# A change to a kernel

A Trainium2 kernel in Tile. Each change is traced through the code before it is run; then its result is given, and at the end why.

## The inputs

From the reference program:

~~~python
kernel_name = 'mk_adj_preln_d4_adj_64_1405c8'
~~~

The reference program's inputs, by name, type and shape:

~~~text
x: float32 [8, 2048, 64]
adj: float32 [2048, 2048]
L0_gnn_embedding: float32 [2048, 16]
L0_gnn_weight: float32 [16, 3, 64, 64]
L0_gnn_bias: float32 [16, 64]
L1_gnn_intervention_value: float32 [1, 64]
L1_gnn_W1: float32 [64, 128]
L1_gnn_b1: float32 [64]
L1_gnn_W2: float32 [64, 64]
L1_gnn_b2: float32 [64]
L2_gnn_w_nl: float32 [64, 2]
L2_gnn_b_nl: float32 [64]
L2_gnn_w_out: float32 [64, 64]
L2_gnn_b_out: float32 [64]
L3_gnn_a: float32 [128, 1]
~~~

## The kernel

This version passes the check below. Parts that the changes do not touch are left out, as marked.

~~~python
from contextlib import ExitStack, nullcontext
import concourse.bass as bass
import concourse.tile as tile
from concourse import mybir
from concourse.masks import make_identity
from concourse._compat import with_exitstack
F32 = mybir.dt.float32
F32R = mybir.dt.float32r
BF16 = mybir.dt.bfloat16
I32 = mybir.dt.int32
U8 = mybir.dt.uint8
U16 = mybir.dt.uint16
# ... lines 13 to 20 left out
def kernel_body(tc: tile.TileContext, *args):
    nc = tc.nc
    with tc.tile_pool(name="flagp", bufs=1) as flagp:
        flag = flagp.tile([1, 1], I32, name="flag")
        last = uniform_path(tc, flag, *args)
        with tc.issue_after(last.ins):
# ... lines 27 to 32 stand in the diff
    tc: tile.TileContext,
    flag: bass.AP,
    x: bass.AP,
    adj: bass.AP,
    embedding: bass.AP,
    weight: bass.AP,
# ... lines 39 to 42 left out
    w2: bass.AP,
    b2: bass.AP,
    w_nl: bass.AP,
    b_nl: bass.AP,
    w_out: bass.AP,
    b_out: bass.AP,
# ... lines 49 to 55 stand in the diff
    NCH = N // P
    NB = N // 512
    D, K = weight.shape[0], weight.shape[1]
    DG = 512 // C
    G2 = 2 * NCH
    dram = ctx.enter_context(tc.tile_pool(name="dram", bufs=1, space=bass.MemoryType.DRAM))
    pro, prx = ExitStack(), ExitStack()
    psums = [pro.enter_context(tc.tile_pool(name="psump", bufs=1, space=bass.MemoryType.PSUM))]
# ... lines 64 to 66 left out
    work = ctx.enter_context(tc.tile_pool(name="work", bufs=2))
# ... lines 68 to 76 left out
    xs = [dram.tile([P, NCH, 2 * C], F32, name=f"xs{p}") for p in range(NP)]
    hs = [dram.tile([P, NCH, 2 * C], F32, name=f"hs{p}") for p in range(NP)]
    crowD = dram.tile([1, N], F32, name="crowD")
    biasD = dram.tile([P, NCH, C], F32, name="biasD")
# ... lines 81 to 83 left out
    wgD = dram.tile([P, D, 2 * P], F32, name="wgD")
# ... lines 85 to 88 left out
    def bank(tag, name):
        return psums[-1].tile([P, 512], F32, tag=tag, name=name)
    def keep_warm(tag, times):
        warm = bank(tag, "warm")
        for _ in range(times):
            nc.tensor.matmul(warm[:, :P], ones, ones, start=True, stop=True)
    def block(tag, name, bufs):
        return work.tile([P, 4, 2 * C], F32, tag=tag, name=name, bufs=bufs)
    ident = consts.tile([P, P], F32, name="ident")
    nc.gpsimd.memset(ident, 0.0)
    order = [nc.gpsimd.affine_select(
        out=ident, in_=ident, compare_op=ALU.not_equal, fill=1.0, base=0,
# ... lines 101 to 106 left out
    def part(nb):
        return slice(4 * nb, 4 * nb + 4)
# ... lines 109 to 114 left out
    def nodes(acc):
        return acc.rearrange("p j f -> p (j f)").rearrange("p (e j c) -> p j e c", e=2, c=C)
    def load_x(layer, p, nb, queue=nc.sync):
        acc = block("acc", f"acc_{layer}_{p}_{nb}", 2)
        fill_x(acc, layer, p, nb, queue)
        return acc
    def fill_x(acc, layer, p, nb, queue=nc.sync):
        if layer == 0:
            return queue.dma_start(runs(acc), runs_of(x, p, nb))
# ... lines 124 to 130 stand in the diff
    def store_planes(h, layer, p, nb):
        pl = bits(block("sq", f"pl_{layer}_{p}_{nb}", 1).rearrange("p t f -> p (t f)"))
        hv = bits(h.rearrange("p t f -> p (t f)")).rearrange("p (q s) -> p s q", s=2)
        pl = pl.rearrange("p (s q) -> p s q", s=2)
        for s in range(2):
            nc.scalar.copy(pl[:, s], hv[:, s])
        nc.gpsimd.dma_start(hp[layer][p][nb].rearrange("s p q -> p s q"), pl)
    splits = []
    def split_next():
        if splits:
            splits.pop(0)()
    def load_planes(layer, p, nb, pool):
        t = pool.tile([P, 512], F32, tag="hb", name=f"pt_{layer}_{p}_{nb}", bufs=hbufs[-1])
        pt = bits(t).rearrange("f (s n) -> f s n", s=2)
        for s in range(2):
            nc.sync.dma_start(
                pt[:, s],
                hp[layer][p][nb, s].rearrange("p (t f) -> (p t) f", t=4),
                transpose=True,
            )
        return pt
# ... lines 152 to 157 left out
    def load_crow(nb, name, tag="crow"):
        t = work.tile([P, 512], F32, tag=tag, name=f"crow_{name}", bufs=2)
        nc.sync.dma_start(t, crowD[:, nb * 512:(nb + 1) * 512].to_broadcast([P, 512]))
        return t
# ... lines 162 to 171 left out
    def norm_stages(xt, name, done, out_):
# ... lines 173 to 175 left out
        nc.vector.tensor_reduce(each(mean), nodes(xt), axis=AX.X, op=ALU.add)
        for e in range(2):
            firsts.append(nc.vector.scalar_tensor_tensor(
                split(z)[:, :, e], each(mean)[:, :, e, None].to_broadcast([P, 4, C]), -1.0 / C,
                nodes(xt)[:, :, e], op0=ALU.mult, op1=ALU.add
# ... lines 181 to 190 left out
        powers.append(nc.gpsimd.tensor_tensor(rstd, var, mhalf, op=ALU.pow))
        yield
        h = z if out_ is None else out_
        scales.append(nc.vector.scalar_tensor_tensor(
            groups(h), g, 0.0, rstd[:, :, None].to_broadcast([P, 8, C]), op0=ALU.max, op1=ALU.mult
        ))
        done(h)
        yield
    def norm_relu(xt, name, done, out_=None):
        n = norm_stages(xt, name, done, out_)
        next(n)
        pending.append([n, 2])
    def go_on():
        with tc.issue_after(ahead.pop().ins) if ahead else nullcontext():
            for e in list(pending):
                next(e[0])
                e[1] -= 1
                if e[1] == 0:
                    pending.remove(e)
        if lastp:
            split_next()
        ahead.clear()
        if later:
            later.pop(0)()
    def all_done():
        while pending:
            go_on()
    copies, joined = [], []
    lastp = []
    hbufs = [2]
    def halves(src, name, pool=None, later=None):
        pool, bufs = (mids[-1], 6) if pool is None else (pool, 4)
# ... lines 223 to 230 left out
    def scaled(ps, out, crow):
        crow, to = (a.rearrange("p (t q) -> p t q", t=4) for a in (crow, out))
        ahead.append(nc.vector.tensor_tensor(
            to, ps.rearrange("p (q t) -> p t q", t=4), crow, op=ALU.mult
# ... lines 235 to 237 left out
    def product(hl, nb, name, out, crow, fill={}, tag="mm"):
        ps = bank(tag, f"bv_{name}")
        chunks(ps, hl, nb, range(NCH), fill)
        return scaled(ps, out, crow)
    def chunks(ps, hl, nb, ms, fill={}):
        for m in ms:
            for i in range(2):
                nc.tensor.matmul(
                    ps, hl[m // 4][i][:, m % 4, :], bt(m)[:, nb * 512:(nb + 1) * 512],
                    start=(m == 0 and i == 0), stop=(m == NCH - 1 and i == 1),
                )
            if m in fill:
                fill[m]()
    def transposed(src, name):
        pt = psums[-1].tile([P, 4, P], F32, tag="tr", name=f"pt_{name}")
# ... lines 253 to 259 left out
    l0 = ExitStack()
    l0t = ctx.enter_context(tc.tile_pool(name="l0t", bufs=1))
    def term(k, name):
        if k == 1:
            return l0t.tile([P, 512], F32, tag="t1", name=name, bufs=4)
        return l0f.tile([P, 512], F32, tag="tf", name=name, bufs=3)
# ... lines 266 to 272 stand in the diff
                also(z)
            stored.append(
                (nc.gpsimd if xt is None else nc.scalar).dma_start(hs[p][:, part(nb), :], z)
# ... lines 276 to 298 stand in the diff
        if p == 1:
            t = term(1, nm).rearrange("p (j f) -> p j f", j=4)
        else:
            t = block("acc" if nb < 2 else "crow", nm, 2)
        loads.append(fill_x(t, 0, p, nb, queue))
        x01.append(t)
# ... lines 305 to 307 left out
    def load_dg(q):
        loads.append(nc.gpsimd.dma_start(dg[q], bass.AP(
# ... lines 310 to 318 left out
    def load_adj(m):
        loads.append(nc.gpsimd.dma_start(bt(m), rows_of(adj, m)))
    def pool_loads(behind, what):
        order.append(behind)
        for f, i in what:
            with tc.issue_after(order[-1].ins):
                f(i)
            order.append(loads[-1])
    def behind_a(f, made):
        with tc.issue_after(chain_a[-1].ins) if chain_a else nullcontext():
            f()
        chain_a.append(made[-1])
    def sign(m):
        def half(hf):
            part_ = slice(hf * (N // 2), (hf + 1) * (N // 2))
            signs.append(nc.scalar.activation(bt(m)[:, part_], btf(m)[:, part_], AF.Sign))
        for hf in range(2):
            behind_a(lambda: half(hf), signs)
    crows = []
    def make_crow(nb):
        pg = transposed(lambda t: cols[:, 4 * nb + t, :].to_broadcast([P, P]), f"c_{nb}")
        tag = "crow" if nb < 2 else "acc"
        crow = work.tile([P, 512], F32, tag=tag, name=f"crow_{nb}", bufs=2)
        nc.vector.tensor_copy(
            crow.rearrange("p (t q) -> p t q", t=4),
            pg.rearrange("p t n -> p (t n)").rearrange("p (q t) -> p t q", t=4),
        )
        nc.gpsimd.dma_start(crowD[:, nb * 512:(nb + 1) * 512], crow[0:1, :])
        crows.append(crow)
# ... lines 348 to 352 left out
    def load_emb(_):
        loads.append(nc.gpsimd.dma_start(
# ... lines 355 to 357 left out
    def load_bias(_):
        loads.append(nc.gpsimd.dma_start(bias8, bass.AP(
            tensor=bias.tensor, offset=bias.offset, ap=[[0, P // D], [C, D], [1, C]]
        )))
    def make_mask():
        nc.gpsimd.memset(mask, 1.0)
        for base, step, sign_ in ((0, -D, 1), (D - 1, D, -1)):
            last = nc.gpsimd.affine_select(
                out=mask[:, :, 0], in_=mask[:, :, 0], compare_op=ALU.is_ge, fill=0.0,
# ... lines 367 to 369 left out
    def turn_emb(last):
        pe = bank("tr", "pe")
        with tc.issue_after(last.ins):
# ... lines 373 to 378 left out
    def bias_products(last):
        for g in range(2):
            pb = bank("tr", f"pb_{g}")
            with tc.issue_after(last.ins):
                nc.tensor.matmul(pb, eT[:, g * P:(g + 1) * P], bd, start=True, stop=True)
            chain_v.append(nc.vector.tensor_copy(bnb[g], pb))
            nc.gpsimd.dma_start(
                biasD[:, 8 * g:8 * g + 8, :], bnb[g].rearrange("p (j c) -> p j c", c=C)
# ... lines 387 to 393 left out
    def behind_v(f):
        with tc.issue_after(chain_v[-1].ins) if chain_v else nullcontext():
            f()
    def low():
        behind_v(rests.pop(0))
        chain_v.append(lows[-1])
    norms = []
    def stage(k, i):
        p, nb = norm_order[k]
        if i == 0:
            norms.append(norm_0(
# ... lines 405 to 408 left out
                x01[k],
# ... lines 410 to 432 left out
    for _ in range(2):
# ... lines 434 to 438 left out
    with tc.issue_after(order[-1].ins):
# ... lines 440 to 461 left out
    with tc.issue_after(order[-1].ins):
        pool_loads(powers[1], plan[1])
    for m in range(NCH):
# ... lines 465 to 469 left out
        if m % 2 and m < 12:
# ... lines 471 to 473 left out
            if k == 6:
                with tc.issue_after(order[-1].ins):
                    order.append(nc.gpsimd.tensor_tensor(
                        bd.rearrange("p (j c) -> p j c", c=C), bias8.to_broadcast([P, 8, C]),
                        mask.to_broadcast([P, 8, C]), op=ALU.mult,
# ... lines 479 to 487 left out
        if m > 0:
            with tc.issue_after(last.ins):
                last = step(1, m - 1, banks[1])
        if m > 13:
            with tc.issue_after(last.ins):
                for nb in (0, 1) if m == 14 else (2, 3):
                    make_crow(nb)
    with tc.issue_after(last.ins):
        step(1, NCH - 1, banks[1])
    t1T, hl1 = [], []
    for nb in range(NB):
        t1T.append(scaled(banks[0][nb], term(1, f"t1T_0_0_{nb}"), crows[nb]))
        store_t(1, 0, nb, t1T[nb])
    def to_TD(ps, nb):
        tx = work.tile([P, 512], F32, tag="z", name=f"t1T_0_1_{nb}a", bufs=3)
        scaled(ps, tx, crows[nb])
        store_t(1, 1, nb, tx)
    def go_back(nb):
        hl1.append(back(t1T[nb], 0, nb))
    go_back(0)
    for nb in range(3):
        to_TD(banks[1][nb], nb)
    nm = "0_1_3a"
    tx = work.tile([P, 512], F32, tag="z", name=f"t1T_{nm}", bufs=3)
# ... lines 512 to 526 left out
    psums.append(tip.enter_context(tc.tile_pool(
        name="psumt", bufs=2, space=bass.MemoryType.PSUM, reuse_waits="tile"
# ... lines 529 to 531 left out
    l0q = l0r.enter_context(tc.tile_pool(name="l0q", bufs=1, side="right"))
    wgs = l0q.tile([P, D, 2 * P], F32, name="wgs")
# ... lines 534 to 539 left out
    def col(src, width, name, t=None):
        t = consts.tile([P, width], F32, name=name) if t is None else t
        for hf in range(2):
            nc.sync.dma_start(t[hf * C:(hf + 1) * C, :], src)
        return t
    b2r = consts.tile([P, C], F32, name="b2r")
    nc.sync.dma_start(b2r, b2[None, :].to_broadcast([P, C]))
    b1c = consts.tile([P, 1], F32, name="b1c")
    b1s = consts.tile([P, 1], F32, name="b1s")
    def make_weights():
# ... lines 550 to 556 left out
        for i, w in enumerate((w1[:, :C], w1[:, C:], w2, w_out)):
            for hf in range(2):
                hs_ = slice(hf * C, (hf + 1) * C)
                nc.sync.dma_start(raw[hs_, i, hs_], w)
        yield
        tr, pr = (block("z", f"wz{i}", 3) for i in (1, 2))
        nc.vector.tensor_copy(tr, transposed(lambda t: raw[:, t, :], "wT"))
        nc.vector.tensor_copy(w1e, tr[:, 1])
        ps = psums[-1].tile([P, 4, P], F32, tag="tr", name="wP")
        b2b, bnb = b2c.to_broadcast([P, P]), bnl.to_broadcast([P, P])
# ... lines 567 to 584 left out
    def feat(i, name):
        if i == 0:
            return term(1, name)
        return lastp[0].tile([P, 512], F32, tag="fm", name=name, bufs=4)
    two = (slice(0, C), slice(C, P))
    mapped = []
    def back_two(fTs, wmat, name):
        ps = psums[-1].tile([P, 2, 512], F32, tag="big", name=f"bn_{name}")
        for i, fT in enumerate(fTs):
            for t in range(4):
                for hf in range(2):
                    for bb in range(2):
                        at = t * P + hf * C
                        mapped.append(nc.tensor.matmul(
                            ps[two[hf], bb, (4 * i + t) * C:(4 * i + t + 1) * C],
                            fT[two[bb], at:at + C], wmat[two[bb], two[bb]],
# ... lines 601 to 603 left out
    def back_whole(fT, wmat, name):
        ps = bank("mm", f"bn_{name}").rearrange("p (t f) -> p t f", t=4)
# ... lines 606 to 610 left out
    relus, turned = [], {}
    def begin_next(n, q):
        if n >= len(items):
            return
        layer, p = items[n]
        nm = f"{layer}_{p}_{q}"
        hl, gT = ops.setdefault(n, ([], []))
        if layer == 2:
            hl.append(halves(load_h(p, q, nm, lastp[0]), nm))
            return
        pt = turned.pop(q) if q in turned else load_planes(1, p, q, lastp[0])
        with tc.issue_after(relus[-1].ins) if relus else nullcontext():
            gT.append(join_planes(pt, feat(0, f"gT_{nm}")))
        if q == 0:
            nc.scalar.copy(gT[0][:, 0:1], ivt)
    def first_operand(q):
        hl, gT = ops[0]
        hl.append(halves(back_whole(gT[q], w1e, f"u_{q}"), f"u_{q}"))
    def halve_two(n, q):
        if n < NP:
            hl, gT = ops[n]
            ps = back_two(gT[q:q + 2], w1e, f"u_{n}_{q}")
            for i in range(2):
                hl.append(halves(ps[:, 4 * i:4 * i + 4], f"u_{n}_{q + i}"))
    def rows4(r, times=4):
        return r.rearrange("p (b c) -> p b c", b=2)[:, None].to_broadcast([P, times, 2, C])
    def store_h(z, p, nb):
        nc.gpsimd.dma_start(hs[p][:, part(nb), :], z)
    def keep(p, nb, acc, name, more, store=store_h):
        norm_relu(acc, name, lambda z: store(z, p, nb))
        nc.gpsimd.tensor_tensor(nodes(acc), nodes(acc), more, op=ALU.add)
        kept.append(nc.gpsimd.dma_start(xs[p][:, part(nb), :], acc))
    t0s = []
    def restage(p, q):
        h = block("z", f"h_{p}_{q}", 3)
        nc.sync.dma_start(h, hs[p][:, part(q), :])
        t0s.append((h, p, q))
    def turn_t0():
        if t0s:
            h, p, nb = t0s.pop(0)
            t0T = to_feat(h, term(0, f"t0T_{p}_{nb}"), f"t0_{p}_{nb}")
            store_t(0, p, nb, t0T)
    rows_ = [consts.tile([P, 1], F32, name=f"rows_{hf}") for hf in range(2)]
    def make_emb(nb):
        if nb == 0:
            for hf in range(2):
                nc.vector.tensor_reduce(
                    rows_[hf], ident.rearrange("p (r h d) -> p h r d", h=2, d=D)[:, hf],
                    axis=AX.XY, op=ALU.add,
                )
        e4 = term(0, f"e4_{nb}").rearrange("p (t r d) -> p t r d", t=4, r=8)
        for r in range(8):
            nc.gpsimd.tensor_copy(e4[:, :, r], emb[:, part(nb), :])
        et = term(0, f"et_{nb}").rearrange("p (t n) -> p t n", t=4)
        pt = transposed(lambda t: e4[:, t].rearrange("p r d -> p (r d)"), f"e_{nb}")
        nc.scalar.copy(et, pt)
        nc.sync.dma_start(embD[:, part(nb), :P], et)
        e2 = term(0, f"e2_{nb}")[:, :4 * C].rearrange("p (t j n) -> p (t j) n", t=4, j=4)
        ev = et.rearrange("p t (j h n) -> p h (t j) n", j=4, h=2)
        nc.vector.tensor_scalar(e2, ev[:, 0], rows_[0], None, op0=ALU.mult)
        nc.vector.scalar_tensor_tensor(e2, ev[:, 1], rows_[1], e2, op0=ALU.mult, op1=ALU.add)
        nc.sync.dma_start(embD[:, part(nb), P:], e2.rearrange("p (t j) n -> p t (j n)", t=4))
    def make_wg(hf):
        ih = slice(hf * (C // 2), (hf + 1) * (C // 2))
        def raw(k, up=0):
            t = term(0, f"wr_{hf}_{k}_{up}")
            nc.gpsimd.memset(t, 0.0)
            for r in range(4):
                nc.sync.dma_start(
                    t[32 * r + D * up:32 * r + D * up + D, :].rearrange("d (i o) -> d i o", o=D),
                    weight[:, k, ih, D * r:D * r + D],
                )
            return t.rearrange("d (i o) -> d o i", o=D)
        def to(k):
            return wgs[:, :, k * C + hf * (C // 2):k * C + (hf + 1) * (C // 2)]
        w0_, w2_, w1_ = raw(0), raw(2), raw(1)
        nc.vector.tensor_tensor(to(0), w0_, w2_, op=ALU.subtract)
        nc.vector.tensor_scalar(to(2), w2_, 2.0, None, op0=ALU.mult)
        nc.vector.tensor_copy(to(1), w1_)
        nc.vector.tensor_scalar(to(3), raw(2, 1), 2.0, None, op0=ALU.mult)
        if hf:
            nc.sync.dma_start(wgD, wgs)
# ... lines 693 to 706 stand in the diff
            nc.sync.dma_start(
# ... lines 708 to 722 stand in the diff
        nxt, srcs, t1T = [], {}, []
# ... lines 724 to 747 stand in the diff
            def turn(q, tiles, p):
                return lambda: nxt.append(back(tiles[q], p, q))
            if own and nb > 0:
                fill[8] = turn(nb - 1, t1T, p)
            elif after and not own:
# ... lines 753 to 765 stand in the diff
                t1T.append(t)
            go_on()
            go_on()
            if i < NCH:
                nc.gpsimd.dma_start(rows_of(MD, i), btf(i))
        if own:
            def late(nxt=nxt, t1T=t1T, p=p):
                nxt.append(back(t1T[3], p, 3))
        if after:
            hl = nxt
    all_done()
    tip.close()
    psums.pop()
    pgs, pls = ExitStack(), ExitStack()
    psg = pgs.enter_context(tc.tile_pool(
        name="psumg", bufs=2, space=bass.MemoryType.PSUM, reuse_waits="tile"
    ))
# ... lines 783 to 794 stand in the diff
            for nb, ps in enumerate(lasts):
                multiply(
                    ps, hl[m // 4][i][:, m % 4, :], bt(m)[:, (nb + 1) * 512:(nb + 2) * 512],
                    start=(m == order_l[0] and i == 0), stop=(m == order_l[-1] and i == 1),
                )
# ... lines 800 to 803 left out
    rights.pop().close()
    wps = ExitStack()
    wp = wps.enter_context(tc.tile_pool(name="wp", bufs=1, side="right", reuse_waits="tile"))
    wg = wp.tile([P, D, 2 * P], F32, name="wg")
# ... lines 808 to 817 left out
    def load_group(g):
        cs = slice(g * P, (g + 1) * P)
        nc.sync.dma_start(tts[g % 2], TD[:, :2, :, cs].rearrange("b k i n -> (k i) b n"))
        for hf in range(2):
            nc.sync.dma_start(t2s[g % 2][two[hf]], TD[:, 2, :, cs].rearrange("b i n -> i b n"))
    gens, moved, pys = [], {}, []
    def gen_tile(g, i, h):
        pool = psg if not pys or len(gens) % 3 < 2 else psums[-1]
        tag = "gen" if pool is psg else "genx"
        gens.append(pool.tile([P, 2, 512], F32, tag=tag, name=f"gen_{g}_{i}_{h}"))
        return gens[-1]
    def make_w(g, i):
        e = es_[g]
        ps = [gen_tile(g, i, h) for h in range(2)]
        if i < 4:
            w, per, at = w1s[g % 2], 4, 4 * i
            wide, row, cols_ = P, e[:, :P], slice(0, P)
        else:
            w, per, at = w2, 8, 8 * (i - 4)
            wide, row, cols_ = C, e[:, P:], slice(P, 2 * P)
        for o in range(per):
            for r in range(4):
                rs = slice(32 * r, 32 * r + 32)
                multiply(
                    ps[r // 2][:, r % 2, o * wide:(o + 1) * wide],
                    wg[rs, at + o, cols_], row[rs, :], start=True, stop=True,
                )
        for h in range(2):
            to = w.rearrange("p n (r o) -> p r n o", r=4)[:, 2 * h:2 * h + 2, :, at:at + per]
            src = ps[h].rearrange("p r (o n) -> p r n o", o=per)
            moved[h] = (nc.vector.tensor_copy, nc.scalar.copy)[h](to, src)
# ... lines 849 to 855 left out
    for nb in range(1, NB):
        t = scaled(lasts[nb - 1], term(1, f"t2T_0_3_{nb}c"), crow_l[nb - 1])
# ... lines 858 to 861 left out
    mids.pop()
    hbufs.append(1)
    typs = ExitStack()
    typ = typs.enter_context(tc.tile_pool(name="typ", bufs=1, reuse_waits="tile"))
    pys.append(ExitStack())
    psums.append(pys[0].enter_context(tc.tile_pool(
        name="psumy", bufs=1, space=bass.MemoryType.PSUM, reuse_waits="tile"
    )))
# ... lines 870 to 896 stand in the diff
                )
            if T == 1:
                nb, t = divmod(g, 4)
# ... lines 900 to 921 stand in the diff
            if g:
                load_e(g + 1)
# ... lines 924 to 935 stand in the diff
    l0.close()
    pys.pop().close()
    psums.pop()
    pgs.close()
    adjr = ctx.enter_context(tc.tile_pool(name="adjr", bufs=1, side="right", reuse_waits="tile"))
# ... lines 941 to 943 left out
    psums.append(ctx.enter_context(tc.tile_pool(
        name="psum", bufs=2, space=bass.MemoryType.PSUM, reuse_waits="tile"
    )))
    mids.append(ctx.enter_context(tc.tile_pool(name="hlq", bufs=1, reuse_waits="tile")))
# ... lines 948 to 951 left out
    lastp.append(ctx.enter_context(tc.tile_pool(name="lastp", bufs=1)))
    last_z = []
    x1_add(last_z.append)
    all_done()
    while splits:
        split_next()
# ... lines 958 to 960 left out
    bad = lastp[0].tile([P, NCH, NB], F32, name="bad")
    tested = []
    def test_load():
# ... lines 964 to 967 left out
        st = lastp[0].tile([P, 512], F32, name="st", bufs=3)
        nc.sync.dma_start(st, adj[rows, part_])
        mt = lastp[0].tile([P, 512], BF16, name="mt", bufs=3)
        nc.sync.dma_start(mt, MD[part_, rows], transpose=True)
        tested.append((st, mt))
    def test(k):
        i, q = divmod(k, NB)
        st, mt = tested[k]
        junk = lastp[0].tile([P, 512], U8, name="junk")
# ... lines 977 to 981 left out
    def test_end():
        for op, lim in ((ALU.is_gt, THRESHOLD), (ALU.is_lt, 0.0)):
            w = lastp[0].tile([P, NCH, 1], F32, name="w", bufs=2)
            nc.vector.tensor_scalar(w, cols, lim, None, op0=op)
            nc.vector.tensor_tensor(bad[:, :, 0:1], bad[:, :, 0:1], w, op=ALU.add)
        tot = lastp[0].tile([P, 1], F32, name="tot")
# ... lines 988 to 992 left out
    def step1(n, p, st, hl, gT):
        last = st == 2
        nm = f"1_{p}_{st}"
        g_new, hl_new, crow_of = [], [], {}
        def map_two(nb):
            ph = [bank("tr", f"ph_{nm}_{nb}_{bb}") for bb in range(2)]
            w = w1v2 if st else w1vT
            for i in range(2):
                for bb in range(2):
                    nc.tensor.matmul(
                        ph[bb][two[bb ^ i], :], w[two[bb], two[bb]], gT[nb + i][two[bb], :],
                        start=True, stop=True,
                    )
            for i in range(2):
                for bb in range(2):
                    nc.scalar.copy(gT[nb + i][two[bb], :], ph[bb][two[bb ^ i], :])
        def maps_two(nb):
            return back_two(g_new[nb:nb + 2], w2T if last else w1e2, f"{nm}_{nb}")
        def finish_two(nb, ps):
            if not last:
                nc.vector.tensor_tensor(ps, ps, rows4(r1e, 8), op=ALU.add)
            for i in range(2):
                pn = ps[:, 4 * i:4 * i + 4]
                if last:
                    acc = load_x(1, p, nb + i)
                    nc.vector.tensor_tensor(nodes(acc), pn, nodes(acc), op=ALU.add)
# ... lines 1019 to 1024 left out
        def sums_of(nb):
            crow_of[nb] = load_crow(nb, f"{nm}_{nb}")
# ... lines 1027 to 1029 left out
        def add(nb):
# ... lines 1031 to 1033 left out
            if not last:
                k = 2 * (8 * p + 4 * st + nb)
                with tc.issue_after(gadd.ins):
                    test(k)
                    test(k + 1)
        if n == 0 and st == 0:
            return first_step(
                hl, gT, crow_of, g_new, hl_new, nm, map_two, maps_two, finish_two, scale, add
# ... lines 1042 to 1045 left out
        fill = {}
        if st == 0:
            fill = {4: lambda: begin_next(n, 3)}
        chunks(ps0, hl, 0, halves_of[0], fill)
        rest = carry.pop()() if carry else None
# ... lines 1051 to 1056 left out
        chunks(ps1, hl, 1, halves_of[0])
        chunks(ps0, hl, 0, halves_of[1])
        scale(ps0, 0)
        add(0)
        go_on()
# ... lines 1062 to 1064 left out
        chunks(ps1, hl, 1, halves_of[1])
        scale(ps1, 1)
        add(1)
        go_on()
        if ahead_x:
            x1_add()
        ps2 = sums_of(2)
        fill = {}
        if last and n + 1 < NP:
            fill = {5: lambda: begin_next(n + 1, 0), 11: lambda: begin_next(n + 1, 1)}
        chunks(ps2, hl, 2, range(NCH), fill)
# ... lines 1076 to 1079 left out
        go_on()
        if ahead_x:
            x1_load(p + 1, 2 * st + 1)
        fill = {}
        if last and n + 1 < NP:
            fill = {6: lambda: begin_next(n + 1, 2), 9: lambda: halve_two(n + 1, 0)}
        elif last:
            fill = {
                4: lambda: (begin_next(n + 1, 0), begin_next(n + 1, 1)),
                12: lambda: begin_next(n + 1, 2),
            }
        ps3 = sums_of(3)
        chunks(ps3, hl, 3, range(NCH), fill)
        scale(ps3, 3)
        add(3)
        go_on()
        if ahead_x:
            x1_add()
# ... lines 1098 to 1102 left out
    def first_step(hl, gT, crow_of, g_new, hl_new, nm, map_two, maps_two, finish_two, scale, add):
        two_ = [psums[-1].tile([P, 2, 512], F32, tag="big", name=f"bv2_{i}") for i in range(2)]
        sums = [two_[nb // 2][:, nb % 2] for nb in range(NB)]
        def crow(nb):
            crow_of[nb] = load_crow(nb, f"{nm}_{nb}")
        crow(0)
        crow(1)
        for nb in range(NB):
            chunks(sums[nb], hl, nb, range(KEEP))
# ... lines 1112 to 1114 left out
        for nb in range(NB):
            chunks(sums[nb], hl, nb, range(KEEP, NCH))
            scale(sums[nb], nb)
            if nb < 2:
                crow(nb + 2)
# ... lines 1120 to 1123 left out
            go_on()
# ... lines 1125 to 1127 left out
        with tc.issue_after(products[-1].ins):
            x1_add()
            x1_add()
# ... lines 1131 to 1135 left out
    def layer1(n, p):
        hl, gT = ops[n]
        for st in range(3):
            hl, gT = step1(n, p, st, hl, gT)
        if n == NP - 1:
            begin_next(n + 1, 3)
    accs, es, zs, pS, totals = [], [], {}, {}, []
    sel = lastp[0].tile([P, P], F32, name="sel")
# ... lines 1144 to 1146 left out
    def finish2(g, count=1):
        pn = back_two(es[g:g + count], wos, f"2_{g}")
        for i in range(count):
# ... lines 1150 to 1155 left out
            nc.vector.tensor_tensor(nodes(acc), pn[:, 4 * i:4 * i + 4], nodes(acc), op=ALU.add)
            norm = lambda k=g + i, acc=acc, nm=f"3_{p}_{nb}": norm_relu(
# ... lines 1158 to 1162 left out
    def sums(g):
        p, nb = divmod(g, NB)
# ... lines 1165 to 1173 left out
        if nb == NB - 1 or g + 2 == NP * NB:
            if not final:
                four = lastp[0].tile([P, 2 * C], F32, name="four")
# ... lines 1177 to 1185 left out
                if g + 2 == NP * NB:
                    totals.pop()()
                    with tc.issue_after(mapped[-1].ins):
# ... lines 1189 to 1195 left out
    def outputs(p):
        for nb in range(NB):
            acc = accs[NB * p + nb]
            for e in range(2):
                half = nodes(acc)[:, :, e]
                nc.vector.scalar_tensor_tensor(
                    half, pS[p][:, None, e * C:(e + 1) * C].to_broadcast([P, 4, C]), 1.0 / N, half,
# ... lines 1203 to 1207 left out
    def layer2(n, p):
        hl, _ = ops[n]
        def behind_all(q):
            with tc.issue_after(products[-1].ins), tc.issue_after(squares[-1].ins):
                begin_next(n + 1, q)
        def maps(g):
            if g == 0:
                return carry.pop()()()
# ... lines 1216 to 1220 left out
        for nb in range(NB):
            g = NB * p + nb
            nm = f"2_{p}_{nb}"
            crow = load_crow(nb, nm)
            plan = [(3, go_on), (10, go_on)]
# ... lines 1226 to 1237 left out
            plan.append((13 if g <= single else 9, lambda: totals.pop()() if totals else None))
            fill = {m: (lambda m=m: [f() for at, f in plan if at == m]) for m, _ in plan}
            e = lastp[0].tile([P, 512], F32, tag="st", name=f"e_{nm}", bufs=3)
# ... lines 1241 to 1248 left out
    for _ in range(3):
# ... lines 1250 to 1275 left out
):
    nc = tc.nc
    P = 128
    B, N, C = x.shape
    NP = B // 2
    NCH = N // P
    NB = N // 512
    D, K = weight.shape[0], weight.shape[1]
# ... lines 1284 to 1287 left out
    work = ctx.enter_context(tc.tile_pool(name="g_work", bufs=2))
    small = ctx.enter_context(tc.tile_pool(name="g_small", bufs=2))
    dram = ctx.enter_context(tc.tile_pool(name="g_dram", bufs=1, space=bass.MemoryType.DRAM))
    psum = ctx.enter_context(tc.tile_pool(name="g_psum", bufs=2, space=bass.MemoryType.PSUM))
    adjT = adjp.tile([P, NB, NCH, 512], F32, name="adjT")
    xs = [dram.tile([P, NCH, 2 * C], F32, name=f"g_xs{p}") for p in range(NP)]
    def node_tile(name):
        return work.tile([P, NCH, 2 * C], F32, tag="nm", name=name)
    def feat_tile(name):
        return work.tile([P, N], F32, tag="fm", name=name)
    def blk(tag, name, parts=P):
        return work.tile([parts, 512], F32, tag=tag, name=name)
# ... lines 1300 to 1307 left out
    def load_x(layer, p):
        xt = work.tile([P, NCH, 2 * C], F32, tag="x", name=f"x_{layer}_{p}")
        if layer == 0:
            for bb in range(2):
                nc.sync.dma_start(
                    xt[:, :, bb * C:(bb + 1) * C], x[2 * p + bb].rearrange("(j p) c -> p j c", p=P)
                )
        else:
            nc.sync.dma_start(xt, xs[p])
        return xt
# ... lines 1318 to 1329 left out
    def norm_relu(xt, name, pad=0):
        if pad:
            h = work.tile([P, NCH, 2, C + pad], F32, tag="nm", name=f"h_{name}")
            hg = h.rearrange("p j b c -> p (j b) c")[:, :, :C]
        else:
            h = node_tile(f"h_{name}")
            hg = groups(h)
        mean = small.tile([P, G2], F32, name="mean")
        nc.vector.tensor_reduce(mean, groups(xt), axis=AX.X, op=ALU.add)
        nc.vector.tensor_scalar(mean, mean, 1.0 / C, None, op0=ALU.mult)
        nc.vector.tensor_tensor(hg, groups(xt), spread(mean, C), op=ALU.subtract)
        var = small.tile([P, G2], F32, name="var")
        for q in range(4):
            sq = blk("blkb", f"sq_{name}_{q}")
            nc.scalar.activation(sq.rearrange("p (g c) -> p g c", c=C), hg[:, 8 * q:8 * q + 8, :], AF.Square)
            nc.vector.tensor_reduce(
                var[:, 8 * q:8 * q + 8], sq.rearrange("p (g c) -> p g c", c=C), axis=AX.X, op=ALU.add
            )
        nc.vector.tensor_scalar(var, var, 1.0 / C, EPS, op0=ALU.mult, op1=ALU.add)
        rstd = small.tile([P, G2], F32, name="rstd")
        nc.gpsimd.tensor_tensor(rstd, var, mhalf, op=ALU.pow)
        nc.vector.scalar_tensor_tensor(
            hg, hg, 0.0, spread(rstd, C), op0=ALU.max, op1=ALU.mult
        )
        return h
# ... lines 1355 to 1361 left out
        for nb in range(NB):
# ... lines 1363 to 1392 left out
        for hf in range(2):
# ... lines 1394 to 1416 left out
        for hf in range(2):
# ... lines 1418 to 1425 left out
        for hf in range(2):
# ... lines 1427 to 1431 left out
        for hf in range(2):
# ... lines 1433 to 1443 left out
        for hf in range(2):
# ... lines 1445 to 1464 left out
        for hf in range(2):
# ... lines 1466 to 1478 left out
    def layer0(p, xt, h, hook):
        nm = f"0_{p}"
        t1T = feat_tile(f"t1T_{p}")
        t1 = node_tile(f"t1_{p}")
        for nb in range(NB):
# ... lines 1484 to 1502 left out
        for nb in range(NB):
# ... lines 1504 to 1508 left out
            for t in range(4):
# ... lines 1510 to 1512 left out
                for dg in range(D // DG):
                    y = psum.tile([P, 2, 512], F32, tag="big", name=f"y_{p}_{j}_{dg}")
                    for k in range(K):
                        for bb in range(2):
                            hs = slice(bb * C, (bb + 1) * C)
# ... lines 1518 to 1543 left out
        for nb in range(NB):
# ... lines 1545 to 1579 left out
        for nb in range(NB):
# ... lines 1581 to 1589 left out
        for nb in range(NB):
# ... lines 1591 to 1633 left out
        nc.vector.tensor_tensor(hg, hg, spread(Ef, C), op=ALU.mult)
# ... lines 1635 to 1743 left out
def kernel(**inputs):
# ... lines 1745 to 1750 left out
    arrays, args = {}, []
    for name in _INS:
        a = _np.ascontiguousarray(inputs[name])
        arrays[f"in_{name}_dram"] = a
        args.append(nc.dram_tensor(f"in_{name}_dram", a.shape, _mybir.dt.from_np(a.dtype), kind="ExternalInput").ap())
    for i, (shape, dtype) in enumerate(_OUTS):
        dt = _mybir.dt.from_np(_np.dtype(dtype))
        args.append(nc.dram_tensor(f"out_{i}_dram", shape, dt, kind="ExternalOutput").ap())
# ... lines 1759 to 1763 left out
~~~

## The check

Each version is built for the chip and then run in the instruction-level simulator with its race detector on. The run must end, and the outputs must be finite and agree with the reference within bounds. A version can fail by a data race, a semaphore race, a deadlock, NaN or inf, wrong values, a read of memory that it has not written, or a refusal by the build. The simulator fills memory that was never written with NaN and refuses most reads of bytes that still belong to an earlier tile. Tile gives a tile its slot at its first write; tiles of one tag take their slots in the order in which the code first writes them, while other ready work may be reordered; a deadlock over slots is found when the kernel is built.

## Change 1, to the kernel above

~~~diff
--- before.py
+++ after.py
@@ -27,6 +27,25 @@
             other = nc.values_load(flag[0:1, 0:1], min_val=0, max_val=1)
         with tc.If(other > 0):
             general_path(tc, *args)
+class InOrder:
+    def __init__(self, tc):
+        self._nc, self.on = tc.nc, False
+        for name in ("tensor", "vector", "scalar", "gpsimd", "sync"):
+            setattr(self, name, Engine(self, tc, getattr(tc.nc, name)))
+    def __getattr__(self, name):
+        return getattr(self._nc, name)
+class Engine:
+    def __init__(self, owner, tc, engine):
+        self._owner, self._tc, self._engine, self._last = owner, tc, engine, None
+    def __getattr__(self, name):
+        f = getattr(self._engine, name)
+        def issue(*args, **how):
+            if not self._owner.on:
+                return f(*args, **how)
+            with self._tc.issue_after(self._last.ins) if self._last else nullcontext():
+                self._last = f(*args, **how)
+            return self._last
+        return issue
 @with_exitstack
 def uniform_path(
     ctx: ExitStack,
@@ -49,7 +68,7 @@
     a: bass.AP,
     out: bass.AP,
 ):
-    nc = tc.nc
+    nc = InOrder(tc)
     P = 128
     B, N, C = x.shape
     NP = B // 2
@@ -124,7 +143,7 @@
         return queue.dma_start(acc, xs[p][:, part(nb), :])
     def load_h(p, nb, name, pool):
         t = pool.tile([P, 4, 2 * C], F32, tag="hb", name=f"hb_{name}", bufs=hbufs[-1])
-        (nc.sync if lastp else nc.scalar).dma_start(t, hs[p][:, part(nb), :])
+        nc.sync.dma_start(t, hs[p][:, part(nb), :])
         return t
     def bits(t):
         return t.bitcast(U16)
@@ -266,7 +285,7 @@
     def t_rows(k, p, nb):
         return TD[2 * p:2 * p + 2, k, :, nb * 512:(nb + 1) * 512]
     def store_t(k, p, nb, t):
-        nc.sync.dma_start(t_rows(k, p, nb), t)
+        (nc.gpsimd if k else nc.scalar).dma_start(t_rows(k, p, nb), t)
     def norm_0(p, nb, also=None, xt=None):
         def done(z):
             if also is not None:
@@ -276,23 +295,14 @@
             )
         if xt is not None:
             return norm_stages(xt, f"0_{p}_{nb}", done, None)
-        acc = load_x(0, p, nb)
-        norm_relu(acc, f"0_{p}_{nb}", done)
-        add_bias(acc, p, nb)
-    def add_bias(acc, p, nb):
-        bn = l0q.tile([P, 4, C], F32, name="bn", bufs=1)
-        nc.sync.dma_start(bn, biasD[:, part(nb), :])
-        nc.gpsimd.tensor_tensor(
-            nodes(acc), nodes(acc), bn[:, :, None, :].to_broadcast([P, 4, 2, C]), op=ALU.add
-        )
-        kept.append(nc.gpsimd.dma_start(xs[p][:, part(nb), :], acc))
+        norm_relu(x0s.pop(0), f"0_{p}_{nb}", done)
     hlp = ExitStack()
     mids.append(hlp.enter_context(tc.tile_pool(name="hlp", bufs=1)))
     chain, kept = [], []
     prox = prx.enter_context(tc.tile_pool(name="prox", bufs=1))
     emb = consts.tile([P, NCH, D], F32, name="emb")
     norm_order = tuple((p, nb) for nb in range(NB) for p in range(2))
-    x01, loads = [], []
+    x01, x0s, loads = [], [], []
     def load_x01(queue):
         p, nb = norm_order[len(x01)]
         nm = f"x_{p}_{nb}"
@@ -693,14 +703,16 @@
     def source(kind, p, q):
         if kind == "b":
             t = l0q.tile([P, 512], F32, tag="hb", name=f"t1b_{q}", bufs=hbufs[-1])
-            nc.scalar.dma_start(t, t_rows(1, p, q))
+            nc.sync.dma_start(t, t_rows(1, p, q))
             return lambda: back(t, p, q)
         h = load_h(p, q, f"0_{p}_{q}", l0q)
         t0s.append((h, p, q))
         return lambda: halves(h, f"0_{p}_{q}")
     x1s = []
     def x1_load(p, nb):
-        acc = load_x(1, p, nb)
+        acc = load_x(0, p, nb)
+        bn = work.tile([P, 4, C], F32, tag="bn", name=f"bn_{p}_{nb}", bufs=1)
+        nc.sync.dma_start(bn, biasD[:, part(nb), :])
         yt = block("z", f"yt_{p}_{nb}", 3)
         yv = yt.rearrange("(m u) j f -> u m (j f)", u=4)
         for u in range(4):
@@ -708,15 +720,26 @@
                 yv[u].rearrange("m (e t c) -> m e t c", e=2, t=4),
                 yD[nb][u, 2 * p:2 * p + 2].rearrange("e t m c -> m e t c"),
             )
-        x1s.append((p, nb, acc, yt))
+        x1s.append((p, nb, acc, yt, bn))
     def x1_add(to=None):
-        p, nb, acc, yt = x1s.pop(0)
+        p, nb, acc, yt, bn = x1s.pop(0)
         nc.vector.tensor_tensor(acc, acc, yt, op=ALU.add)
+        nc.vector.tensor_tensor(
+            nodes(acc), nodes(acc), bn[:, :, None, :].to_broadcast([P, 4, 2, C]), op=ALU.add
+        )
         keep(p, nb, acc, f"1_{p}_{nb}", b2r[:, None, None].to_broadcast([P, 4, 2, C]),
              lambda z, p, nb: to(z) if to else splits.append(lambda: store_planes(z, 1, p, nb)))
     steps = make_weights()
     rounds = [("b", 0), ("b", 1), ("a", 2), ("b", 2), ("a", 3), ("b", 3)]
-    hl, crow_next = hl1, [load_crow(0, "0_0_0b")]
+    hl, rows_c = hl1, []
+    def load_ahead(i):
+        rows_c.append(load_crow(i % 4, f"0_{i}"))
+        if i < 8:
+            x0s.append(load_x(0, 2 + i // 4, i % 4))
+        if i // 4 in (2, 4):
+            restage(i // 8 - 1, i % 4)
+    load_ahead(0)
+    nc.on = True
     for n, (kind, p) in enumerate(rounds):
         after = rounds[n + 1] if n + 1 < len(rounds) else None
         own = kind == "a"
@@ -724,24 +747,17 @@
         for nb in range(NB if after else 1):
             i = 4 * n + nb
             nm = f"0_{p}_{nb}{kind}"
-            crow = crow_next.pop()
-            crow_next.append(load_crow((nb + 1) % NB, f"{nm}_next"))
+            crow = rows_c.pop(0)
             waiting = len(t0s)
+            load_ahead(i + 1)
+            if after and not own:
+                srcs[nb] = source(*after, nb)
             if i < 8:
                 norm_0(2 + i // 4, nb)
-            elif i < 16:
-                acc = load_x(0, i // 4 - 2, nb)
-                add_bias(acc, i // 4 - 2, nb)
-            if i // 4 in (2, 4):
-                restage(i // 8 - 1, nb)
-            if i // 4 == 2:
-                make_emb(nb)
-            elif i in (16, 18):
-                make_wg((i - 16) // 2)
-            elif i in (13, 15):
+            if i < 4:
+                make_emb(i)
+            elif i in (12, 14):
                 next(steps)
-            if after and not own and nb < 3:
-                srcs[nb] = source(*after, nb)
             fill = {}
             def make(q, src):
                 return lambda: nxt.append(src[q]())
@@ -753,13 +769,14 @@
                 if nb in (1, 2):
                     fill[8] = make(nb - 1, srcs)
                 elif nb == 3:
-                    srcs[3] = source(*after, 3)
                     fill[6] = make(2, srcs)
                     fill[10] = make(3, srcs)
             if kind == "b" and nb == 0 and n and rounds[n - 1][0] == "a":
                 fill[2] = late
             if waiting:
                 fill[12] = turn_t0
+            if i in (16, 18):
+                fill[14] = lambda i=i: make_wg((i - 16) // 2)
             t = product(hl, nb, nm, term(1 if own else 2, f"t{2 - own}T_{nm}"), crow, fill=fill)
             store_t(1 if own else 2, p, nb, t)
             if own:
@@ -783,12 +800,9 @@
     psl = pls.enter_context(tc.tile_pool(
         name="psuml", bufs=1, space=bass.MemoryType.PSUM, reuse_waits="tile"
     ))
-    steps_y = []
-    def multiply(*args, **how):
-        with tc.issue_after(steps_y[-1].ins) if steps_y else nullcontext():
-            steps_y.append(nc.tensor.matmul(*args, **how))
+    multiply = nc.tensor.matmul
     lasts = [psl.tile([P, 512], F32, tag=f"l{nb}", name=f"bv_3_{nb}c") for nb in range(1, NB)]
-    crow_l = crow_next + [load_crow(2, "l_2"), load_crow(3, "l_3", "acc")]
+    crow_l = rows_c + [load_crow(2, "l_2"), load_crow(3, "l_3", "acc")]
     order_l = tuple(range(KEEP, NCH)) + tuple(range(KEEP))
     def last_step(m):
         for i in range(2):
@@ -870,27 +884,39 @@
     tts.append(typ.tile([P, B, P], F32, name="tt_1"))
     t2s.append(typ.tile([P, B, P], F32, name="t2_1"))
     yps, yss = {}, {}
-    def apply_w(g, u):
+    def apply_k(g, u, k, hfs=(0, 1)):
         T, s_ = divmod(u, 2)
-        if s_ == 0:
-            yps[g, T] = psums[-1].tile([P, 2, 512], F32, tag="yb", name=f"yb_{g}_{T}")
         yp, tt, t2 = yps[g, T], tts[g % 2], t2s[g % 2]
         wa = w1s[g % 2].rearrange("p (j q) o -> p q j o", j=4)
         wb = w2.rearrange("p (j n) o -> p n j o", j=4)
-        for k in range(2):
-            for hf, t in ((hf, t) for hf in range(2) for t in range(4)):
-                n_ = 8 * T + 4 * s_ + t
-                q_ = D * hf + n_
-                lhsT, rhs = ((tt, wa[:, q_]), (t2[two[hf]], wb[two[hf], n_]))[k]
-                multiply(
-                    yp[32 * t:32 * t + 32, hf, s_ * 4 * C:(s_ + 1) * 4 * C],
-                    lhsT.rearrange("p b (j q) -> p (b j) q", j=4)[:, :, q_], rhs,
-                    start=(k == 0), stop=(k == 1),
-                )
-        if s_ == 1:
+        for hf, t in ((hf, t) for hf in hfs for t in range(4)):
+            n_ = 8 * T + 4 * s_ + t
+            q_ = D * hf + n_
+            lhsT, rhs = ((tt, wa[:, q_]), (t2[two[hf]], wb[two[hf], n_]))[k]
+            multiply(
+                yp[32 * t:32 * t + 32, hf, s_ * 4 * C:(s_ + 1) * 4 * C],
+                lhsT.rearrange("p b (j q) -> p (b j) q", j=4)[:, :, q_], rhs,
+                start=(k == 1 and s_ == 0), stop=(k == 0 and s_ == 1),
+            )
+    def apply_w(g, i):
+        T = i // 3
+        if i in (0, 3):
+            yps[g, T] = psums[-1].tile([P, 2, 512], F32, tag="yb", name=f"yb_{g}_{T}")
+        if i == 0:
+            apply_k(g, 0, 1)
+            apply_k(g, 0, 0, (0,))
+        elif i == 1:
+            apply_k(g, 0, 0, (1,))
+            apply_k(g, 1, 1)
+        elif i == 3:
+            apply_k(g, 2, 1)
+            apply_k(g, 3, 1)
+        else:
+            apply_k(g, (1, 2, 3)[(i - 2) // 2 if i == 2 else i - 3], 0)
+        if i in (2, 5):
             if T == 0:
                 yss[g] = typ.tile([P, 2, 4, 4 * C], F32, tag="ys", name=f"ys_{g}", bufs=2)
-            ys = yss[g]
+            ys, yp = yss[g], yps[g, T]
             for hf in range(2):
                 (nc.scalar.copy, nc.vector.tensor_copy)[hf](
                     ys[:, hf, 2 * T:2 * T + 2, :].rearrange("p s f -> p (s f)"), yp[:, hf]
@@ -900,22 +926,21 @@
                 yr = ys.rearrange("(x j) h u f -> j x h u f", j=4)
                 yd = yD[nb][:, :, t].rearrange("t b (j h u) c -> j (t b) h u c", h=2, j=4)
                 for j in range(4):
-                    nc.sync.dma_start(yd[j], yr[j][:, :, :, j * C:(j + 1) * C])
+                    nc.gpsimd.dma_start(yd[j], yr[j][:, :, :, j * C:(j + 1) * C])
     def beside(g, at):
-        with tc.issue_after(moved[0].ins), tc.issue_after(moved[1].ins):
+        if at == 0:
+            split_next()
+            go_on()
+        elif x1s:
+            x1_add()
+        else:
+            go_on()
+        q = g // 4 - 1
+        if g % 4 == 2 and q >= 0:
             if at == 0:
-                split_next()
-                go_on()
-            elif x1s:
-                x1_add()
+                turned[q] = load_planes(1, 0, q, typ)
             else:
-                go_on()
-            q = g // 4 - 1
-            if g % 4 == 2 and q >= 0:
-                if at == 0:
-                    turned[q] = load_planes(1, 0, q, typ)
-                else:
-                    begin_next(0, q)
+                begin_next(0, q)
     for g in range(NCH):
         if g + 1 < NCH:
             load_group(g + 1)
@@ -924,12 +949,12 @@
         for i in range(6):
             if g + 1 < NCH:
                 make_w(g + 1, i)
-            if i < 4:
-                apply_w(g, i)
+            apply_w(g, i)
             if i in (1, 4):
                 beside(g, i // 4)
         if g % 4 == 3:
             x1_load(0, g // 4)
+    nc.on = False
     typs.close()
     hbufs.append(2)
     wps.close()
~~~

### Trace

1. The diff, in order.
 - `InOrder`/`Engine` wrap the five engines. While `on` is true, each call is traced under `issue_after` of that engine's previous call.
 - `load_h` moves to the sync queue. `store_t` moves to gpsimd (k > 0) or scalar (k = 0).
 - `add_bias` goes away. `x1_load` reads `x` and `biasD` into a new `work` tag "bn", bufs=1, and `x1_add` adds it.
 - `load_ahead` moves x and `restage` loads one trip earlier. `source` also moves up.
 - `make_emb` moves to trips 0-3, the weight steps to 12 and 14, and `make_wg` into `fill[14]`.
 - `multiply` becomes the wrapped matmul.
 - `apply_w` is re-split over six calls with new start/stop flags on PSUM tag "yb". The `yD` stores move to gpsimd.

2. Wrapper. Can its edges form a cycle by themselves? `self._last` always names an earlier call on the same engine, and the explicit `issue_after` users also name earlier instructions, so every such edge points backward in program order. A cycle therefore needs a slot wait: a tile's first write standing in program order before the last reader of the tile whose slot it takes. With the reordering gone, each tag has to be walked.

3. Tags "crow" and "acc", bufs 2. `load_ahead(0)` takes crow 0 and x 0. Trip 0 takes crow 1 and x 1. Trip 1 asks for crow 2, which needs crow 0's slot, and crow 0 was read by `scaled` at the end of trip 0. Each x is popped by `norm_0` on its own trip. The printed norm stages read `nodes(xt)` in the first stage, run at once by `next(n)`; lines 181-190 are left out. Trip 7 pops x 7; none is loaded for i = 8. Trip 20 pops crow 20 and loads row 21 % 4 = 1. `crow_l` is then rows 1, 2, 3 for `lasts` 1, 2, 3, so the count agrees.

4. Tag "hb", bufs 2. For a2, trips 4 and 5 load h0 and h1. Trip 6 loads h2 into h0's slot. Its `make(0)` ran in trip 5 at m=8 and its `turn_t0` at m=12. Trip 7 loads h3, needing h1, which trip 6 consumed at m=8 and m=12. The early `srcs[3]` therefore finds a slot already released in program order.

5. The `t0s` queue and tag "z", bufs 3. Does the earlier `restage` pile up? Trip 7 starts with [h2], adds r0 then h3, and turns h2. Trip 8 adds r1 and turns r0. Trip 9 adds r2 and turns h3. Trip 10 adds r3, with r1 and r2 live and r0's slot free, and turns r1. Trips 11 and 12 turn r2 and r3. The z tiles `wz1`, `wz2` come at trip 14, after all four. Trips 15-20 repeat this for p=1 and the queue empties at trip 20. No first write precedes its releaser.

6. Who wrote what the moved loads read? `restage` for p = 0, 1 reads prologue `hs`. a2's `load_h` at trip 4+q reads `hs[2]`, whose norm began on trip q and finished under the two `go_on()` calls of that trip. a3's reads at trips 12-15 follow norms of trips 4-7. "b" sources on trips 0-3 read TD plane 1, stored by `to_TD` for the first three blocks; the fourth falls in lines 512-526, left out. Tile sees DRAM tiles by access, so changing queues keeps the semaphore waits; the Trainium skill says a queue itself gives no order between DMAs.

7. Operand halves: 6 slots, 4 in use. `nxt[0]`, `nxt[1]` appear in trips nb=1, 2 at m=8. `nxt[2]` at nb=3, m=6 needs hl[0], last read at m=3. `nxt[3]` at m=10 needs hl[1], last read at m=7. The in-order tensor queue meets them in that order. After an own round, `late` appends block 3 at m=2, before its first read at m=12.

8. Tag "tf", bufs 3. `make_emb` takes e4, et, e2, then the product takes e4's slot, already read by the transposes. In `make_wg`, three raw tiles are followed by `raw(2, 1)` only after `to(0)`, which releases `w0_`. `to(2)` and `to(1)` also come before it. The memset's wait points backward.

9. `apply_w` flags. `i=0`: u=0, k=1 starts columns 0-255 in both banks and all four quadrants, then k=0 for hf 0. `i=1`: k=0 for hf 1, then u=1, k=1 with start False on columns 256-511. Does that add to stale data? The Trainium skill states that a `first_mm` clears bits over the whole 2 KiB bank in the written quadrants, and a write on a clear bit overwrites. The start at `i=0` cleared those columns, so it overwrites. `i=2` picks u=1, k=0 and evacuates T=0. `i=3` starts u=2 and writes u=3, both k=1. `i=4` gives index 1, u=2; `i=5` gives index 2, u=3, then T=1 evacuates. Each of the 4 u's gets both k's exactly once, with no second start in a group.

10. Single `w2`: `make_w(g + 1, 4)` rewrites it. Its readers are k=1 calls at i=0, 1, 3, all earlier; i=4 and 5 read only `w1s[g % 2]`, whereas the new weights go to the other parity. `tts`/`t2s` likewise alternate. The one "yb" slot passes from T=0 to T=1 after the copies at i=2. Row tiles of 64 and 128 rows meet in one bank, but the 128-row one overlaps the other's sub-arrays, so the two cannot run side by side.

11. `bn`, bufs 1. In the ordered region loads come at g = 3, 7, 11, 15, with adds at g = 4, 8, 12 and after the loop. Later `first_step` calls `x1_add()` twice, suggesting two loads outstanding. There `nc.on` is False, so the second bn load can be delayed past the first add, which needs only its own acc, yt and bn. The sum x + y + bias + b2 stays the same, and layer-1 readers use the `xs` that `keep` stores. The tag costs 1 KiB in `work` against 1 KiB removed from `l0q`; the total cannot be formed.

12. `x1_load` after g%4==3 reads `yD[nb]`, whose gpsimd stores for T=1 were traced at i=5 of that same g. `beside` loses its `moved` edges, but both engines are now ordered anyway.

13. No fault stands. The riskiest new access is the start-less write of columns 256-511, closed by `start=(k == 1 and s_ == 0)` issued first in each bank. The remaining risks are slot cycles through left-out lines and SBUF space. The forecast is that the version will pass.

Verdict before the run: it passes the check (chance of passing: 73 in 100).

### Result

The version passed the check.

## Why change 1 passed

A near version deadlocked:

~~~text
DeadlockException: Deadlock detected!
Tile wz2_1842 (needed by I-1855, InstTensorCopy from kernel.py::46) is waiting for a slot of tag 'z' of pool 'work' (bufs=3); all of that tag's slots are held by h_1_0_1837, wz0_1723, wz1_1841.
Tile crow_0_17_1921 (needed by I-1922, InstDMACopy from kernel.py::46) is waiting for a slot of tag 'crow' of pool 'work' (bufs=2); all of that tag's slots are held by crow_0_15_1782, crow_0_16_1835.
Tile pt_t0_3_2_1905 (needed by I-1906, InstMatmult from kernel.py::46) is waiting for a slot of tag 'tr' of pool 'psumt' (bufs=2); all of that tag's slots are held by wP_1850, wb1s_1856.
[cut]
~~~

From that version to this one:

~~~diff
--- before.py
+++ after.py
@@ -757,5 +757,5 @@
             if i < 4:
                 make_emb(i)
-            elif i in (13, 15):
+            elif i in (12, 14):
                 next(steps)
             fill = {}
@@ -897,5 +897,5 @@
                 yp[32 * t:32 * t + 32, hf, s_ * 4 * C:(s_ + 1) * 4 * C],
                 lhsT.rearrange("p b (j q) -> p (b j) q", j=4)[:, :, q_], rhs,
-                start=(k == 1 and s_ == 0), stop=(k == 0),
+                start=(k == 1 and s_ == 0), stop=(k == 0 and s_ == 1),
             )
     def apply_w(g, i):
~~~

The closest place is the `work` tag "z" (bufs=3) around the weight steps. Each tile gets its slot at its first write, and the wrapper keeps each engine in program order, so that write must not need a reader that depends on it or that is queued, on one of these engines, behind work that does.

`load_ahead(i + 1)` restages where its own argument meets `i // 4 in (2, 4)`, so `h_1_0` is loaded in trip 15; its `turn_t0` comes in trip 16, since trip 15 turns the older entry. The line `elif i in (12, 14): next(steps)` puts the second step, which writes `wz1` and `wz2`, in trip 14. `h_0_3` was turned in trip 12, so no restaged tile is live, and `wz0`, `wz1`, `wz2` fit the three slots.

The near version ran that step in trip 15, after `load_ahead(16)`. Its message shows this: `wz2` waits while `h_1_0`, `wz0`, `wz1` hold "z". The message also shows `pt_t0_3_2`, trip 15's turn, waiting for "tr" slots held by `wP` and `wb1s`. Likely their readers are the write to `wz2` itself or queue behind it, so the tensor queue never reaches trip 16's turn. The weight step's middle is left out. The rule is the check's slot rule, and the message confirms it. The other hunk changes only `stop`; no message line shown concerns it.

The trace in hindsight. Step 5 decided it: `wz1`, `wz2` come at trip 14, after all four first-round restages have been turned. It says that trips 15-20 repeat the pattern for p=1, which puts `h_1_0` in trip 15, but it does not point out that this is only one trip after the weight step, which is the margin the near version lost. Steps 3, 5 and 6 leaned on left-out lines (norm stages, weight steps, the fourth TD block). Step 11 guessed at loads outstanding in `first_step`, and step 10's claim that the two row tiles cannot overlap is an inference. The pass settles slot cycles and space at build, and the values in the simulator; it does not settle step 10 on the chip.

To carry over. When engines are pinned to program order and loads move a trip ahead, list per tag the tiles live at each first write, and check that a helper taking several slots runs before the next early load, not after it.
